# A change to a kernel

A Trainium2 kernel in raw Bass. Each change is traced through the code before it is run; then its result is given, and at the end why.

## The inputs

The reference program's inputs, by name, type and shape:

~~~text
L0_attn_a_hidden_states: float32 [8, 512, 256]
L0_attn_a_xp_mu: float32 [256]
L0_attn_a_xp_W1: float32 [160, 256]
L0_attn_a_xp_W2: float32 [256, 160]
L0_attn_a_x_bias: float32 [5, 256]
L0_attn_a_r_W: float32 [512, 256]
L0_attn_a_w_A: float32 [64, 256]
L0_attn_a_w_B: float32 [512, 64]
L0_attn_a_w_b: float32 [512]
L0_attn_a_k_W: float32 [512, 256]
L0_attn_a_v_W: float32 [256, 256]
L0_attn_a_g_A: float32 [64, 256]
L0_attn_a_g_B: float32 [256, 64]
L0_attn_a_g_b: float32 [256]
L0_attn_a_bonus: float32 [4, 128]
L0_attn_a_gn_w: float32 [256]
L0_attn_a_gn_b: float32 [256]
L0_attn_a_o_W: float32 [256, 256]
L0_attn_b_ln1_g: float32 [256]
L0_attn_b_ln1_b: float32 [256]
L0_attn_b_Wqkv: float32 [256, 768]
L0_attn_b_bqkv: float32 [768]
L0_attn_b_Wo: float32 [256, 256]
L0_attn_b_bo: float32 [256]
L0_attn_b_ln2_g: float32 [256]
L0_attn_b_ln2_b: float32 [256]
L0_attn_b_W1: float32 [256, 1024]
L0_attn_b_b1: float32 [1024]
L0_attn_b_W2: float32 [1024, 256]
L0_attn_b_b2: float32 [256]
L0_ffn_W_exp: float32 [256, 1024]
L0_ffn_b_exp: float32 [1024]
L0_ffn_up_weights: float32 [10, 512, 2, 2]
L0_ffn_up_bias: float32 [1024]
L0_ffn_down_weights: float32 [10, 512, 2, 2]
L0_ffn_W_con: float32 [1024, 256]
L0_ffn_b_con: float32 [256]
L0_ffn_down_bias: float32 [256]
~~~

## The kernel

This version passes the check below. Parts that the changes do not touch are left out, as marked.

~~~python
from contextlib import ExitStack
import numpy as np
import concourse.bass as bass
from concourse import mybir
F32 = mybir.dt.float32
F32R = mybir.dt.float32r
BF16 = mybir.dt.bfloat16
U16 = mybir.dt.uint16
ALU = mybir.AluOpType
ACT = mybir.ActivationFunctionType
AX_X = mybir.AxisListType.X
P = 128
B, T, D = 8, 512, 256
NT = T // P
NC = D // P
H, DK, DV = 4, 128, 64
LR = 64
NMIX, RMIX = 5, 32
NH, HD = 16, 16
HG = 4
NG = NH // HG
FF = 1024
NF = FF // P
EPS = 1e-5
STAGES = 10
LOW = 7
LEVELS = [0, 1, 2, 4, 8, 16, 32, 64]
MIX_ORDER = [1, 2, 0, 3, 4]
AHEAD = [[0, 1], [2], [3], []]
HT = T // 2
RING = 6
NEG = -1e30
COLS = {}
# ... lines 34 to 39 left out
NCOLS = _at
def psum_order():
    o = [("zt", "A", 0), ("zt", "A", 1), ("xl", 0), ("xl", 1)]
    def project(n):
        if n == 1:
            return [("wa",)] + [("w", h) for h in range(H)]
        if n == 2:
            return [("k", h) for h in range(H)]
        if n == 0:
            return [("r", h) for h in range(H)]
        if n == 3:
            return [("v", t) for t in range(2)]
        return [("ga",)] + [("g", c) for c in range(NC)]
# ... lines 53 to 60 left out
    def ffn(tag):
        return ([key for hf in range(2)
                 for key in [("zt", tag, hf)] + [("up", tag, hf, m) for m in range(NF // 2)]]
                + [("dn", tag, t) for t in range(2)])
# ... lines 65 to 86 left out
def hybrid_kernel(nc, io, out):
# ... lines 88 to 93 left out
    with ExitStack() as ctx:
        def sb(name, shape, dt=F32):
            return ctx.enter_context(nc.sbuf_tensor(name, shape, dt))
        class Sem:
            def __init__(self, name, per):
                self.h = ctx.enter_context(nc.semaphore(name))
                self.name, self.per, self.made = name, per, 0
        sems = []
        def sem(name, per=0):
            s = Sem(name, per)
            sems.append(s)
            return s
        def one(s):
            s.made += 1
            return s.h, 1
# ... lines 109 to 119 left out
        wup = sb("w_up", [P, NC, FF])
        wdn = sb("w_down", [P, NF, D])
# ... lines 122 to 128 left out
        upb = sb("up_bias", [P, NF])
# ... lines 130 to 133 left out
        ident = sb("ident", [P, P])
# ... lines 135 to 146 left out
        delta = sb("delta", [P, NC, T])
# ... lines 148 to 155 left out
        dec = sb("decay", [P, H, T])
        dtree = sb("decay_blocks", [P, H, T])
# ... lines 158 to 162 left out
        gate = sb("gate", [P, NC, T])
# ... lines 164 to 171 left out
        NPT = 3
# ... lines 173 to 186 left out
        ring = [ctx.enter_context(nc.psum_tensor(f"ring{i}", [P, T], F32)) for i in range(RING)]
        obank = [ctx.enter_context(nc.psum_tensor(f"attn_out{i}", [P, T], F32)) for i in range(2)]
        wload = sem("weights_loaded")
# ... lines 190 to 278 left out
        consts = sem("constants_set")
        bl_in = sem("butterfly_tile_in")
        bl_cols = sem("butterfly_cols")
        bl_diag = sem("butterfly_diag")
        bl_mat = sem("butterfly_matrix")
        bl_mm = [sem("butterfly_mm_up"), sem("butterfly_mm_down")]
        bl_ev = [sem("butterfly_evac_up"), sem("butterfly_evac_down")]
        bh_t = sem("butterfly_high_same")
        bh_s = sem("butterfly_high")
        bt_mm = sem("w_up_turned")
        bt_ev = sem("w_up_copied")
        pre = sem("biases_ready")
        seeded = sem("seeded")
        flat = big[:, :, :].rearrange("p a t -> p (a t)")
        UW = D + 1
        y_up = flat[:, 0:NF * UW].rearrange("p (t n) -> p t n", t=NF)
        y_up2 = flat[:, NF * UW:2 * NF * UW].rearrange("p (t n) -> p t n", t=NF)
        dflat = mix[:, :, :, :].rearrange("p a c t -> p (a c t)")
        y_dn = flat[:, 2 * NF * UW:2 * NF * UW + NF * D].rearrange("p (t n) -> p t n", t=NF)
        masks_in = flat[:, 2 * NF * UW + NF * D:2 * NF * UW + NF * D + (3 + len(LEVELS)) * P]
        bw = dflat[:, 0:3 * 2 * NF * STAGES].rearrange("p (k w t s) -> p k w t s", k=3, w=2, t=NF)
        perm = dflat[:, 512:512 + LOW * P].rearrange("p (s n) -> p s n", s=LOW)
        bcol = dflat[:, 1408:1408 + 6 * STAGES].rearrange("p (k w s) -> p k w s", k=3, w=2)
        diag = dflat[:, 1536:1536 + 4 * P].rearrange("p (r n) -> p r n", r=4)
        bmat = dflat[:, 2048:2048 + 4 * P].rearrange("p (r n) -> p r n", r=4)
        ystep = v[:, :, :].rearrange("p a b -> p (a b)")[:, 0:4 * D].rearrange("p (r n) -> p r n", r=4)
        scratch = delta[:, :, :].rearrange("p c t -> p (c t)")
        y_st = [scratch[:, 0:2 * UW].rearrange("p (r n) -> p r n", r=2), ystep[:, 0:2, :]]
        tmp_h = scratch[:, 2 * UW:3 * UW]
        bdn = scores[:, :, :, :].rearrange("p h c n -> p (h c n)")[:, 0:NF * D].rearrange("p (t n) -> p t n", t=NF)
        def col(name, i=0):
            return cols[:, COLS[name] + i:COLS[name] + i + 1]
        block = ctx.enter_context(nc.Block())
        dflt = io
        small_loads = [
            (cols[:, :], dflt["cols"]), (ident[:, :], dflt["ident"]), (perm, dflt["perm"]),
            (masks_in, dflt["masks"].rearrange("p s n -> p (s n)")), (bw, dflt["bw"]), (y_dn, dflt["w_con"].rearrange("(t p) n -> p t n", p=P)),
        ]
        def chunked(a):
            return a.rearrange("(c p) n -> p c n", p=P)
# ... lines 319 to 329 left out
        ]
        for tile, name in ((bias_f, "b_con"), (xb[:, 0, :], "down_b"), (bias_o, "bo"), (bias_m, "b2"),
                           (bias_v, "bv")):
            dst = tile[:, :] if name != "down_b" else tile
            loads.append((dst, dflt[name].rearrange("(a n) -> a n", a=1).to_broadcast([P, D])))
        N_SMALL, N_LOADS = len(small_loads), len(loads)
        w_up_dram = dflt["w_exp_t"].rearrange("(t p) n -> t p n", p=P)
        x_dram = dflt["x"].rearrange("b (t p) d -> b p t d", p=P)
        out_dram = out.rearrange("b (t p) d -> b p t d", p=P)
        @block.sync
        def _(sp):
            for dst, src in small_loads:
                sp.dma_start(dst, src).then_inc(wload.h, 16)
            with sp.Fori(0, NF) as t:
                sp.wait_ge(bl_ev[0].h, t * LOW + 1)
                sp.dma_start(y_st[0][:, 0, :], w_up_dram[t]).then_inc(bl_in.h, 16)
            sp.dma_start(x2[:, :, :], x_dram[0]).then_inc(x_in.h, 16)
            sp.sem_inc(x_saved.h, 1)
            with sp.Fori(0, B) as it:
                sp.wait_ge(z_ready.h, it * z_ready.per + 4 * NT)
                sp.sem_inc(sp_gate.h, 1)
                sp.wait_ge(xs_step.h, it * xs_step.per + 1)
                sp.sem_inc(sp_gate.h, 1)
                sp.dma_start(x2[:, :, :], x_dram[it + 1]).then_inc(x_in.h, 16)
                sp.wait_ge(x_ready.h, it * x_ready.per + 8)
                sp.sem_inc(sp_gate.h, 1)
                sp.dma_start(out_dram[it], x[:, :, :]).then_inc(x_out.h, 16)
                sp.wait_ge(x_out.h, it * 16 + 16)
                sp.sem_inc(sp_gate.h, 1)
                sp.sem_inc(x_saved.h, 1)
        @block.gpsimd
        def _(pool):
            for n, (dst, src) in enumerate(loads):
                pool.dma_start(dst, src).then_inc(pre.h, 16)
            nc.gpsimd.memset(zt[:, :, :], 0.0).then_inc(*one(consts))
            nc.gpsimd.memset(scores[:, :, :, :], 0.0).then_inc(*one(consts))
            nc.gpsimd.memset(maxes[:, :, :, :], 0.0).then_inc(*one(consts))
            nc.gpsimd.memset(vaug[:, :, :, :], 1.0).then_inc(*one(consts))
            nc.gpsimd.memset(gat[:, :], 1.0).then_inc(*one(consts))
            nc.gpsimd.memset(power[:, 0, :], EPS).then_inc(*one(consts))
            nc.gpsimd.memset(power[:, 1, :], -0.5).then_inc(*one(consts))
            pool.wait_ge(pre.h, 16 * N_LOADS)
            nc.gpsimd.tensor_tensor(bias_f[:, :], bias_f[:, :], xb[:, 0, :], ALU.add).then_inc(*one(consts))
            pool.wait_ge(consts.h, 8)
            for hf in range(2):
                pool.wait_ge(lns.h, NT * (hf + 1))
                r = rstd[:, 0, 2 * hf:2 * hf + 2]
                nc.gpsimd.tensor_tensor(r, mv[:, 2 * hf:2 * hf + 2, 1], power[:, 0, 2 * hf:2 * hf + 2],
                                        ALU.add).then_inc(*one(rs_step))
                pool.wait_ge(rs_step.h, hf + 1)
                nc.gpsimd.tensor_tensor(r, r, power[:, 1, 2 * hf:2 * hf + 2], ALU.pow).then_inc(rs_ready.h, 1)
            pool.wait_ge(bt_ev.h, NC * NF)
            with pool.Fori(0, B) as it:
                def after(s, k):
                    return s.h, it * s.per + k
                def bank_full(key):
                    return after(full[bank_of[key]], use_of[key] + 1)
                def rsqrt(ready, var, dst, lo, hi):
                    pool.wait_ge(*ready)
                    r = rstd[:, dst, lo:hi]
                    nc.gpsimd.tensor_tensor(r, var[:, lo:hi], power[:, 0, lo:hi], ALU.add).then_inc(*one(rs_step))
                    pool.wait_ge(*after(rs_step, rs_step.made))
                    nc.gpsimd.tensor_tensor(r, r, power[:, 1, lo:hi], ALU.pow).then_inc(*one(rs_ready))
                def norm_half(layer, hf):
                    rsqrt(after(lns, layer * 2 * NT + NT * (hf + 1)), mv[:, :, 1], 0, 2 * hf, 2 * hf + 2)
                for a, n in enumerate(MIX_ORDER):
                    for c in range(NC):
                        pool.wait_ge(*after(mixd_ready, a * NC + c + 1))
                        nc.gpsimd.tensor_tensor(mix[:, a % 3, c, :], mix[:, a % 3, c, :], zt[:, c, 1:T + 1],
                                                ALU.add).then_inc(*one(mix_ready))
                for h in range(H):
                    pool.wait_ge(*after(qf_ready, h + 1))
                    pool.sem_inc(pool_gate.h, 1)
                    nc.gpsimd.tensor_scalar(qu[:, h, :], qf[:, h, :], col("bonus", h), None,
                                            ALU.mult).then_inc(*one(qu_ready))
                for lv in range(1, 8):
                    if lv == 1:
                        pool.wait_ge(*after(dec_ready, H))
                    else:
                        pool.wait_ge(*after(tree_ready, lv - 1))
                    pairs = dblk[lv - 1].rearrange("p h (m two) -> p h m two", two=2)
                    nc.gpsimd.tensor_tensor(dblk[lv], pairs[:, :, :, 0], pairs[:, :, :, 1],
                                            ALU.mult).then_inc(*one(tree_ready))
                pool.wait_ge(*after(tree_ready, 7))
                for lv in range(1, 8):
                    s = LEVELS[lv]
                    for h in range(H):
                        pool.wait_ge(*bank_full(("A", lv, h)))
                        if lv > 1:
                            pool.wait_ge(*after(kg_level, (lv - 2) * H + h + 1))
                        kv = kg[:, h, :].rearrange("p (m two s) -> p m two s", two=2, s=s)[:, :, 0, :]
                        dv = dblk[lv - 1][:, h, :].rearrange("p (m two) -> p m two", two=2)[:, :, 1]
                        nc.gpsimd.tensor_tensor(kv, kv, dv.unsqueeze(2).to_broadcast([P, T // (2 * s), s]),
                                                ALU.mult).then_inc(*one(kg_level))
                rsqrt(after(gstat, 2 * NT), mv[:, :, 1], 0, 0, NT)
                for c in range(NC):
                    pool.wait_ge(*after(oaff_ready, c + 1))
                    pool.wait_ge(*after(gate_ready, c + 1))
                    nc.gpsimd.tensor_tensor(ogate[:, c, :], ogate[:, c, :], gate[:, c, :],
                                            ALU.mult).then_inc(*one(og_ready))
                def plus(out_, a_, bias):
                    return nc.gpsimd.tensor_tensor(out_, a_, bias[:, :].unsqueeze(1).to_broadcast([P, NT, D]),
                                                   ALU.add)
                norm_half(1, 0)
                norm_half(1, 1)
                pool.wait_ge(*after(x_ready, 2))
                plus(xb[:, :, :], x[:, :, :], bias_f).then_inc(*one(xb_ready))
                for hf in range(2):
                    norm_half(2, hf)
                    rsqrt(after(lnb, 2 * hf + 2), rstd[:, 1, :], 2, 2 * hf, 2 * hf + 2)
                pool.wait_ge(*after(z_ready, 3 * NT))
                pool.wait_ge(*after(x_ready, 4))
                plus(xb[:, :, :], z[:, :, :], bias_o).then_inc(*one(xb_ready))
                for t in range(NG):
                    for i, src in enumerate((qp, kp)):
                        pool.wait_ge(*after(qp_ready, 2 * t + i + 1))
                        if t >= 2:
                            pool.wait_ge(*bank_full(("S", t - 2, HG - 1, 2)))
                        pool.sem_inc(pool_gate.h, 1)
                        nc.gpsimd.tensor_copy(rqk[:, t % 2, i, :], src[:, t, :]).then_inc(*one(rqk_ready))
                norm_half(3, 0)
                norm_half(3, 1)
                pool.wait_ge(*after(x2_ready, 2))
                nc.gpsimd.tensor_tensor(xb[:, :, :], x[:, :, :], x2[:, :, :], ALU.add).then_inc(*one(xs_step))
                pool.wait_ge(*after(xs_step, 1))
                plus(xb[:, :, :], xb[:, :, :], bias_m).then_inc(*one(xb_ready))
                norm_half(4, 0)
                norm_half(4, 1)
                pool.wait_ge(*after(x_ready, 6))
                plus(xb[:, :, :], x[:, :, :], bias_f).then_inc(*one(xb_ready))
                norm_half(5, 0)
                norm_half(5, 1)
        rs_step.made -= 2
        @block.scalar
        def _(act):
            with act.Fori(0, NF) as t:
                act.wait_ge(bl_cols.h, t + 1)
                for s in range(LOW):
                    n = t * (2 * LOW) + 2 * s
                    act.wait_ge(bl_mat.h, n + 1)
                    nc.scalar.activation(diag[:, (2 * s) % 4, :], ident[:, :], ACT.Copy,
                                         scale=bcol[:, 0, 0, s:s + 1]).then_inc(bl_diag.h, 1)
                    act.wait_ge(bl_mat.h, n + 2)
                    nc.scalar.activation(diag[:, (2 * s + 1) % 4, :], ident[:, :], ACT.Copy,
                                         scale=bcol[:, 0, 1, LOW - 1 - s:LOW - s]).then_inc(bl_diag.h, 1)
                    act.wait_ge(bl_mm[0].h, t * LOW + s + 1)
                    if s < LOW - 1:
                        nc.scalar.activation(y_st[0][:, (s + 1) % 2, :], ring[s % 2][:, 0:UW],
                                             ACT.Copy).then_inc(bl_ev[0].h, 1)
                    else:
                        nc.scalar.activation(y_up[:, bass.ds(t, 1), :], ring[s % 2][:, 0:UW].unsqueeze(1),
                                             ACT.Copy).then_inc(bl_ev[0].h, 1)
            for m in range(NF):
                for c in range(NC):
                    n = m * NC + c
                    act.wait_ge(bt_mm.h, n + 1)
                    nc.scalar.activation(wup[:, c, m * P:(m + 1) * P], ring[n % 4][:, 0:P],
                                         ACT.Copy).then_inc(*one(bt_ev))
            act.wait_ge(pre.h, 16 * N_LOADS)
            with act.Fori(0, B) as it:
                def after(s, k):
                    return s.h, it * s.per + k
                def bank_full(key):
                    return after(full[bank_of[key]], use_of[key] + 1)
                def bank(key):
                    return ring[bank_of[key]]
                def turned(tag, hf, scale=None, bias=None):
                    key = ("zt", tag, hf)
                    act.wait_ge(*bank_full(key))
                    ps = bank(key)[:, :].rearrange("p (c t) -> p c t", c=NC)
                    dst = zt[:, :, 1 + hf * HT:1 + (hf + 1) * HT]
# ... lines 501 to 506 left out
                    ins.then_inc(*one(zt_ready))
                def evac(key, dst, done, func=ACT.Copy, rows=P, **kw):
                    act.wait_ge(*bank_full(key))
                    nc.scalar.activation(dst, bank(key)[0:rows, :], func, **kw).then_inc(*one(done))
                turned("A", 0)
                turned("A", 1)
# ... lines 513 to 515 left out
                for h in range(H):
                    evac(("w", h), dec[:, h, :], ew_ready, ACT.Exp, bias=col("w_b", h))
                    act.wait_ge(*after(ew_ready, h + 1))
                    nc.scalar.activation(dec[:, h, :], dec[:, h, :], ACT.Exp, scale=-1.0).then_inc(*one(dec_ready))
                for h in range(H):
                    evac(("k", h), kg[:, h, :], kg_ready)
# ... lines 522 to 526 left out
                for c in range(NC):
                    act.wait_ge(*bank_full(("g", c)))
                    nc.scalar.activation(gtanh[:, c, :], bank(("g", c))[:, :], ACT.Tanh,
                                         scale=0.5).then_inc(*one(gt_ready))
# ... lines 531 to 538 left out
                def ffn_half(tag, hf, bias, *affine):
                    turned(tag, hf, *affine)
                    for m2 in range(NF // 2):
                        key = ("up", tag, hf, m2)
                        act.wait_ge(*bank_full(key))
                        for a in range(2):
                            m = 2 * m2 + a
                            ins = nc.scalar.activation(gelu[:, m, hf * HT:(hf + 1) * HT],
                                                       bank(key)[:, a * HT:(a + 1) * HT], ACT.Gelu, bias=bias(m))
                        ins.then_inc(*one(gelu_ready))
                for hf in range(2):
                    ffn_half("F", hf, lambda m: upb[:, m:m + 1])
                for hf in range(2):
                    act.wait_ge(*after(rs_ready, 7 + 2 * hf))
                    for t in (2 * hf, 2 * hf + 1):
                        act.wait_ge(*after(z_ready, 2 * NT + t + 1))
                        nc.scalar.activation(z2[:, t, :], z[:, t, :], ACT.Copy,
                                             scale=rstd[:, 2, t:t + 1]).then_inc(*one(z2_ready))
                    turned("B", hf, "ln1_g", "ln1_b")
                for t in range(NG):
                    evac(("qf", t), qp[:, t, :], qp_ready)
                    evac(("kf", t), kp[:, t, :], qp_ready, ACT.Identity, bias=col("minus_row"))
                def weighted(t):
                    act.wait_ge(*after(pt_used, HG * (t + 1)))
                    if t >= 2:
                        act.wait_ge(*after(attn_ready, t - 1))
                    nc.scalar.activation(osum[:, t % 2, :], obank[t % 2][:, :], ACT.Copy) \
                        .then_inc(*one(osum_ready))
                for t in range(NG):
                    for g in range(HG):
                        n = t * HG + g
                        if n >= NPT:
                            act.wait_ge(*after(pt_used, n - NPT + 1))
                        for i, (lo, hi) in enumerate(((0, 512), (512, 1024), (1024, 1280))):
                            key = ("ST", t, g, i)
                            act.wait_ge(*bank_full(key))
                            nc.scalar.activation(pt[:, n % NPT, lo:hi], bank(key)[:, 0:hi - lo], ACT.Exp,
                                                 scale=HD ** -0.5).then_inc(*one(pt_ready))
                        if g == 0 and t >= 1:
                            weighted(t - 1)
                weighted(NG - 1)
                for hf in range(2):
                    ffn_half("M", hf, lambda m: col("b1", m), "ln2_g", "ln2_b")
                for hf in range(2):
                    ffn_half("G", hf, lambda m: upb[:, m:m + 1])
        @block.vector
        def _(dve):
            for i in range(3):
                dve.sem_inc(bl_mat.h, 1)
            dve.wait_ge(wload.h, 16 * N_SMALL)
            nc.vector.tensor_copy(masks[:, :, :].rearrange("p s n -> p (s n)"), masks_in).then_inc(*one(seeded))
            high = [0]
            def high_stage(src, dst, width, which, kind, s):
                m = 1 << (s - LOW)
                for t in range(NF):
                    if high[0] >= 1:
                        dve.wait_ge(bh_s.h, high[0])
                    high[0] += 1
                    nc.vector.tensor_scalar(tmp_h[:, 0:width], src[:, t, 0:width], bw[:, 0, which, t, s:s + 1], None,
                                            ALU.mult).then_inc(bh_t.h, 1)
                    dve.wait_ge(bh_t.h, high[0])
                    nc.vector.scalar_tensor_tensor(out=dst[:, t, 0:width], in0=src[:, t ^ m, 0:width],
                                                   scalar=bw[:, kind, which, t, s:s + 1], in1=tmp_h[:, 0:width],
                                                   op0=ALU.mult, op1=ALU.add).then_inc(bh_s.h, 1)
            dn_tmp = y_up
            dn_cur = y_dn
            for s in range(STAGES - 1, LOW - 1, -1):
                nxt = {STAGES - 1: dn_tmp, STAGES - 2: y_dn, LOW: bdn}[s]
                if s == LOW:
                    dve.wait_ge(consts.h, 2)
                high_stage(dn_cur, nxt, D, 1, 2, s)
                dn_cur = nxt
            dve.wait_ge(bh_s.h, high[0])
            HDN = high[0]
            dve.sem_inc(bl_ev[0].h, 1)
            with dve.Fori(0, NF) as t:
                nc.vector.tensor_copy(bcol.rearrange("p k w s -> p (k w) s"),
                                      bw.rearrange("p k w t s -> p (k w) t s")[:, :, bass.ds(t, 1), :]
                                      .rearrange("p k t s -> p k (t s)")).then_inc(bl_cols.h, 1)
                dve.wait_ge(bl_cols.h, t + 1)
                for s in range(LOW):
                    for w in range(2):
                        n = 2 * s + w
                        st = s if w == 0 else LOW - 1 - s
                        dve.wait_ge(bl_diag.h, t * 2 * LOW + n + 1)
                        if w == 0:
                            if s >= 2:
                                dve.wait_ge(bl_mm[0].h, t * LOW + s - 1)
                        nc.vector.scalar_tensor_tensor(out=bmat[:, n % 4, :], in0=perm[:, st, :],
                                                       scalar=bcol[:, 2 if w == 0 else 1, w, st:st + 1],
                                                       in1=diag[:, n % 4, :], op0=ALU.mult,
                                                       op1=ALU.add).then_inc(bl_mat.h, 1)
                    dve.wait_ge(bl_mm[1].h, t * LOW + s + 1)
                    if s < LOW - 1:
                        nc.vector.tensor_copy(y_st[1][:, (s + 1) % 2, :],
                                              ring[2 + s % 2][:, 0:D]).then_inc(bl_ev[1].h, 1)
                    else:
                        nc.vector.tensor_copy(wdn[:, bass.ds(t, 1), :],
                                              ring[2 + s % 2][:, 0:D].unsqueeze(1)).then_inc(bl_ev[1].h, 1)
            dve.wait_ge(bl_ev[0].h, NF * LOW + 1)
            high_stage(y_up, y_up2, UW, 0, 1, LOW)
            high_stage(y_up2, y_up, UW, 0, 1, LOW + 1)
            high_stage(y_up, y_up2, UW, 0, 1, LOW + 2)
            dve.wait_ge(bh_s.h, high[0])
            for m in range(NF):
                ins = nc.vector.tensor_tensor(upb[:, m:m + 1], y_up2[:, m, D:UW], col("up_b", m), ALU.add)
            ins.then_inc(*one(seeded))
            dve.wait_ge(bt_ev.h, NC * NF)
            dve.wait_ge(consts.h, 8)
            dve.wait_ge(pre.h, 16 * N_LOADS)
            dve.wait_ge(x_in.h, 16)
            for hf in range(2):
                for t in (2 * hf, 2 * hf + 1):
                    nc.vector.bn_stats(stats[:, t, :], x2[:, t, :]).then_inc(lns.h, 1)
                dve.wait_ge(lns.h, NT * hf + 2)
                for t in (2 * hf, 2 * hf + 1):
                    nc.vector.bn_aggr(mv[:, t, :], stats[:, t, :]).then_inc(lns.h, 1)
                dve.wait_ge(rs_ready.h, hf + 1)
                for t in (2 * hf, 2 * hf + 1):
                    nc.vector.tensor_scalar(z[:, t, :], x2[:, t, :], mv[:, t, 0:1], rstd[:, 0, t:t + 1],
                                            ALU.subtract, ALU.mult).then_inc(z_ready.h, 1)
            with dve.Fori(0, B) as it:
                def after(s, k):
                    return s.h, it * s.per + k
                def bank_full(key):
                    return after(full[bank_of[key]], use_of[key] + 1)
                def bank(key):
                    return ring[bank_of[key]]
                def norm_half(layer, hf, src, ready):
# ... lines 668 to 674 left out
                    for t in tiles:
                        nc.vector.bn_aggr(mv[:, t, :], stats[:, t, :]).then_inc(*one(lns))
                    dve.wait_ge(*after(rs_ready, (1, 4, 6, 10, 12, 14)[layer] + hf * (2 if layer == 2 else 1)))
                    for t in tiles:
                        nc.vector.tensor_scalar(z[:, t, :], src[:, t, :], mv[:, t, 0:1], rstd[:, 0, t:t + 1],
                                                ALU.subtract, ALU.mult).then_inc(*one(z_ready))
                    if layer == 2:
                        sl = slice(2 * hf, 2 * hf + 2)
                        nc.vector.tensor_tensor(rstd[:, 1, sl], rstd[:, 0, sl], rstd[:, 0, sl],
                                                ALU.mult).then_inc(*one(lnb))
                        dve.wait_ge(*after(lnb, 2 * hf + 1))
                        nc.vector.tensor_tensor(rstd[:, 1, sl], rstd[:, 1, sl], mv[:, sl, 1],
                                                ALU.mult).then_inc(*one(lnb))
                def add_back(key, t, res, dst, done):
                    dve.wait_ge(*bank_full(key))
                    nc.vector.tensor_tensor(dst[:, 2 * t:2 * t + 2, :].rearrange("p a b -> p (a b)"), bank(key)[:, :],
                                            res[:, 2 * t:2 * t + 2, :].rearrange("p a b -> p (a b)"),
                                            ALU.add).then_inc(*one(done))
                def values(t):
                    dve.wait_ge(*bank_full(("vb", t)))
                    for a in range(2):
                        ins = nc.vector.tensor_tensor(
                            vaug[:, 2 * t + a, :, 0:HD],
                            bank(("vb", t))[:, a * D:(a + 1) * D].rearrange("p (h d) -> p h d", d=HD),
                            bias_v[:, :].rearrange("p (h d) -> p h d", d=HD), ALU.add)
                    ins.then_inc(*one(vaug_ready))
# ... lines 701 to 809 left out
                def normalised(t):
                    dve.wait_ge(*bank_full(("den", t)))
                    if t >= 2:
                        dve.wait_ge(*after(attn_ready, t - 1))
                    nc.vector.reciprocal(rden[:, t % 2, :], bank(("den", t))[:, :]).then_inc(*one(rden_ready))
                    dve.wait_ge(*after(rden_ready, t + 1))
                    nc.vector.tensor_tensor(attn_t[:, t, :], osum[:, t % 2, :], rden[:, t % 2, :], ALU.mult) \
                        .then_inc(*one(attn_ready))
                def shift(t):
                    dve.wait_ge(*bank_full(("mt", t)))
                    nc.vector.tensor_tensor(qp[:, t, :], bank(("mt", t))[:, :], qp[:, t, :],
                                            ALU.add).then_inc(*one(qm_ready))
                for g in range(HG):
                    row_max(0, g)
# ... lines 824 to 845 left out
                dve.wait_ge(*after(xb_ready, 4))
                for t in range(2):
                    add_back(("dn", "G", t), t, xb, x, x_ready)
        @block.tensor
        def _(pe):
            mm = nc.tensor.matmul
            with pe.Fori(0, NF) as t:
                for s in range(LOW):
                    pe.wait_ge(bl_mat.h, t * 2 * LOW + 2 * s + 3 + 1)
                    if s == 0:
                        pe.wait_ge(bl_in.h, t * 16 + 16)
                    pe.wait_ge(bl_ev[0].h, t * LOW + s + 1)
                    mm(ring[s % 2][:, 0:UW], bmat[:, (2 * s) % 4, :], y_st[0][:, s % 2, :], start=True,
                       stop=True).then_inc(bl_mm[0].h, 1)
                    pe.wait_ge(bl_mat.h, t * 2 * LOW + 2 * s + 3 + 2)
                    if s:
                        pe.wait_ge(bl_ev[1].h, t * LOW + s)
                        src = y_st[1][:, s % 2, :]
                    else:
                        src = bdn[:, bass.ds(t, 1), :].rearrange("p a n -> p (a n)")
                    mm(ring[2 + s % 2][:, 0:D], bmat[:, (2 * s + 1) % 4, :], src, start=True,
                       stop=True).then_inc(bl_mm[1].h, 1)
            pe.wait_ge(bh_s.h, 2 * 3 * NF)
            for m in range(NF):
                for c in range(NC):
                    n = m * NC + c
                    if n >= 4:
                        pe.wait_ge(bt_ev.h, n - 3)
                    nc.tensor.transpose(ring[n % 4][:, 0:P], y_up2[:, m, c * P:(c + 1) * P],
                                        ident[:, :]).then_inc(*one(bt_mm))
            pe.wait_ge(seeded.h, 2)
            pe.wait_ge(pre.h, 16 * N_LOADS)
            pe.wait_ge(consts.h, 8)
            with pe.Fori(0, B) as it:
                def after(s, k):
                    return s.h, it * s.per + k
# ... lines 882 to 897 left out
                def filled(key):
                    return one(full[bank_of[key]])
                def turn(tag, hf, src, ready):
                    ps = take(("zt", tag, hf))
                    for a in range(2):
                        t = 2 * hf + a
                        pe.wait_ge(*ready(t))
                        for c in range(NC):
                            ins = nc.tensor.transpose(ps[:, c * HT + a * P:c * HT + (a + 1) * P],
                                                      src[:, t, c * P:(c + 1) * P], ident[:, :])
                    ins.then_inc(*filled(("zt", tag, hf)))
                def dense(key, w, lo, hi, src, rows=P):
                    ps = take(key)
                    for c in range(NC):
                        ins = mm(ps[0:hi - lo, :], w[:, c, lo:hi], src[:, c, :], start=(c == 0), stop=(c == NC - 1))
                    ins.then_inc(*filled(key))
                def dense_rows(keys, src, w, nk):
                    for key in keys:
                        t2 = key[-1]
                        ps = take(key)
                        for t in range(2):
                            tok = (2 * t2 + t) * P
                            for c in range(nk):
                                ins = mm(ps[:, t * D:(t + 1) * D], src[:, c, tok:tok + P], w[:, c, :],
                                         start=(c == 0), stop=(c == nk - 1))
                        ins.then_inc(*filled(key))
# ... lines 924 to 929 left out
                def low_rank(a, n):
                    pe.wait_ge(*after(xl_ready, 1 if n < 4 else 2))
                    for c in range(NC):
                        ps = take(("x5", n, c))
                        if n < 4:
                            ins = mm(ps[:, :], w2a[32 * n:32 * n + 32, c * P:(c + 1) * P], xl0[32 * n:32 * n + 32, :],
                                     start=True, stop=True)
                        else:
                            ins = mm(ps[:, :], w2b[:, c * P:(c + 1) * P], xl1[:, :], start=True, stop=True)
                        ins.then_inc(*filled(("x5", n, c)))
# ... lines 940 to 1083 left out
                def pv(t, g):
                    n = t * HG + g
                    if g == 0 and t >= 2:
                        pe.wait_ge(*after(osum_ready, t - 1))
                    pe.wait_ge(*after(pt_ready, 3 * n + 3))
                    base = {0: 0, 1: 512, 3: 896, 2: 1024}
                    for jt in range(NT):
                        ins = mm(obank[t % 2][32 * g:32 * g + 32, jt * P:T], vaug[:, jt, n, :],
                                 pt[:, n % NPT, base[jt]:base[jt] + T - jt * P], start=(jt == 0), stop=(jt == NT - 1))
                    ins.then_inc(*one(pt_used))
                def spread_sums(t):
                    pe.wait_ge(*after(osum_ready, t + 1))
                    ps = take(("den", t))
                    mm(ps[:, :], den_row[:, :], osum[:, t % 2, :], start=True, stop=True) \
                        .then_inc(*filled(("den", t)))
                def turn_maxima(t):
                    pe.wait_ge(*after(maxs, 4 * HG * (t + 1)))
                    ps = take(("mt", t))
                    for qt in range(NT):
                        ins = nc.tensor.transpose(ps[:, qt * P:(qt + 1) * P], maxes[:, t % 2, qt, :], ident[:, :])
                    ins.then_inc(*filled(("mt", t)))
# ... lines 1105 to 1133 left out
def layouts(i):
    def c(a):
        return np.ascontiguousarray(a)
    def tiles(a, n):
        return a.reshape(n, P).T
# ... lines 1139 to 1150 left out
    src = np.array([h * HD + d if r == 0 else h * HD + (d + HD // 2) % HD
                    for h in range(NH) for r in range(2) for d in range(HD)])
# ... lines 1153 to 1170 left out
    for kind in range(3):
        for name in ("up_weights", "down_weights"):
            w = i[Fn + name]
            byst = []
            for s in range(STAGES):
                S = 1 << s
# ... lines 1177 to 1191 left out
    o["rope"] = c(np.tile(np.concatenate([np.cos(ang), np.sin(ang) * sign], 0).astype(f), (HG, 1)))
# ... lines 1193 to 1198 left out
def kernel(**inputs):
    import concourse.bacc as _bacc
    from concourse.bass_utils import run_bass_kernel_spmd as _run
    nc = _bacc.Bacc("TRN2", target_bir_lowering=False, num_devices=1)
    arrays, io = {}, {}
    for name, a in layouts(inputs).items():
        arrays[f"in_{name}"] = np.ascontiguousarray(a)
        io[name] = nc.dram_tensor(f"in_{name}", a.shape, mybir.dt.from_np(a.dtype), kind="ExternalInput").ap()
    out = nc.dram_tensor("out", (B, T, D), F32, kind="ExternalOutput").ap()
    hybrid_kernel(nc, io, out)
    r = _run(nc, [arrays], core_ids=[0])
    return r.results[0]["out"]
~~~

## The check

Each version is built for the chip and then run in the instruction-level simulator with its race detector on. The run must end, and the outputs must be finite and agree with the reference within bounds. A version can fail by a data race, a semaphore race, a deadlock, NaN or inf, wrong values, a read of memory that it has not written, or a refusal by the build. The simulator fills memory that was never written with NaN and refuses most reads of bytes that still belong to an earlier tile.

## Change 1, to the kernel above

~~~diff
--- before.py
+++ after.py
@@ -298,14 +298,26 @@
         masks_in = flat[:, 2 * NF * UW + NF * D:2 * NF * UW + NF * D + (3 + len(LEVELS)) * P]
         bw = dflat[:, 0:3 * 2 * NF * STAGES].rearrange("p (k w t s) -> p k w t s", k=3, w=2, t=NF)
         perm = dflat[:, 512:512 + LOW * P].rearrange("p (s n) -> p s n", s=LOW)
-        bcol = dflat[:, 1408:1408 + 6 * STAGES].rearrange("p (k w s) -> p k w s", k=3, w=2)
-        diag = dflat[:, 1536:1536 + 4 * P].rearrange("p (r n) -> p r n", r=4)
-        bmat = dflat[:, 2048:2048 + 4 * P].rearrange("p (r n) -> p r n", r=4)
-        ystep = v[:, :, :].rearrange("p a b -> p (a b)")[:, 0:4 * D].rearrange("p (r n) -> p r n", r=4)
-        scratch = delta[:, :, :].rearrange("p c t -> p (c t)")
-        y_st = [scratch[:, 0:2 * UW].rearrange("p (r n) -> p r n", r=2), ystep[:, 0:2, :]]
-        tmp_h = scratch[:, 2 * UW:3 * UW]
+        bcol = dflat[:, 1408:1408 + 12 * STAGES].rearrange("p (k w j s) -> p k w j s", k=3, w=2, j=2)
+        NSLOT = 8
+        diag = gate[:, :, :].rearrange("p c t -> p (c t)").rearrange("p (r n) -> p r n", r=NSLOT)
+        bmat = x[:, :, :].rearrange("p a d -> p (a d)").rearrange("p (r n) -> p r n", r=NSLOT)
+        y_st = [dec[:, :, :].rearrange("p h t -> p (h t)")[:, 0:4 * UW].rearrange("p (j r n) -> p j r n", j=2, r=2),
+                dtree[:, :, :].rearrange("p h t -> p (h t)")[:, 0:4 * D].rearrange("p (j r n) -> p j r n", j=2, r=2)]
+        NTMP = 3
+        tmp_h = dtree[:, :, :].rearrange("p h t -> p (h t)")[:, 4 * D:4 * D + NTMP * UW] \
+            .rearrange("p (r n) -> p r n", r=NTMP)
+        down_stages = [(y_dn, y_up, D, 1, 2, STAGES - 1), (y_up, y_dn, D, 1, 2, STAGES - 2)]
+        up_stages = [(y_up, y_up2, UW, 0, 1, LOW), (y_up2, y_up, UW, 0, 1, LOW + 1), (y_up, y_up2, UW, 0, 1, LOW + 2)]
+        fold_banks = ring + obank
         bdn = scores[:, :, :, :].rearrange("p h c n -> p (h c n)")[:, 0:NF * D].rearrange("p (t n) -> p t n", t=NF)
+        down_stages.append((y_dn, bdn, D, 1, 2, LOW))
+        N_DOWN, N_UP = len(down_stages) * NF, len(up_stages) * NF
+        N_TURN = NC * NF * P // T
+        def chain_count(t, s, w, j):
+            return t * 4 * LOW + 4 * s + 2 * w + j + 1
+        def step_count(t, s, j):
+            return t * 2 * LOW + 2 * s + j + 1
         def col(name, i=0):
             return cols[:, COLS[name] + i:COLS[name] + i + 1]
         block = ctx.enter_context(nc.Block())
@@ -333,16 +345,14 @@
             dst = tile[:, :] if name != "down_b" else tile
             loads.append((dst, dflt[name].rearrange("(a n) -> a n", a=1).to_broadcast([P, D])))
         N_SMALL, N_LOADS = len(small_loads), len(loads)
-        w_up_dram = dflt["w_exp_t"].rearrange("(t p) n -> t p n", p=P)
+        w_up_dram = dflt["w_exp_t"].rearrange("(t p) n -> p t n", p=P)
         x_dram = dflt["x"].rearrange("b (t p) d -> b p t d", p=P)
         out_dram = out.rearrange("b (t p) d -> b p t d", p=P)
         @block.sync
         def _(sp):
             for dst, src in small_loads:
                 sp.dma_start(dst, src).then_inc(wload.h, 16)
-            with sp.Fori(0, NF) as t:
-                sp.wait_ge(bl_ev[0].h, t * LOW + 1)
-                sp.dma_start(y_st[0][:, 0, :], w_up_dram[t]).then_inc(bl_in.h, 16)
+            sp.dma_start(y_up2, w_up_dram).then_inc(bl_in.h, 16)
             sp.dma_start(x2[:, :, :], x_dram[0]).then_inc(x_in.h, 16)
             sp.sem_inc(x_saved.h, 1)
             with sp.Fori(0, B) as it:
@@ -378,7 +388,7 @@
                                         ALU.add).then_inc(*one(rs_step))
                 pool.wait_ge(rs_step.h, hf + 1)
                 nc.gpsimd.tensor_tensor(r, r, power[:, 1, 2 * hf:2 * hf + 2], ALU.pow).then_inc(rs_ready.h, 1)
-            pool.wait_ge(bt_ev.h, NC * NF)
+            pool.wait_ge(bt_ev.h, N_TURN)
             with pool.Fori(0, B) as it:
                 def after(s, k):
                     return s.h, it * s.per + k
@@ -462,29 +472,45 @@
         rs_step.made -= 2
         @block.scalar
         def _(act):
-            with act.Fori(0, NF) as t:
+            def high_stages(first, stages):
+                n = first
+                for src, dst, width, which, kind, s in stages:
+                    for t in range(NF):
+                        if n >= NTMP:
+                            act.wait_ge(bh_s.h, n - NTMP + 1)
+                        nc.scalar.activation(tmp_h[:, n % NTMP, 0:width], src[:, t, 0:width], ACT.Copy,
+                                             scale=bw[:, 0, which, t, s:s + 1]).then_inc(bh_t.h, 1)
+                        n += 1
+            act.wait_ge(wload.h, 16 * N_SMALL)
+            high_stages(0, down_stages)
+            with act.Fori(0, NF // 2) as t:
+                def diagonals(s):
+                    for w in range(2):
+                        for j in range(2):
+                            if s >= 2:
+                                act.wait_ge(bl_mat.h, chain_count(t, s - 2, w, j))
+                            st = s if w == 0 else LOW - 1 - s
+                            nc.scalar.activation(diag[:, (4 * s + 2 * w + j) % NSLOT, :], ident[:, :], ACT.Copy,
+                                                 scale=bcol[:, 0, w, j, st:st + 1]).then_inc(bl_diag.h, 1)
                 act.wait_ge(bl_cols.h, t + 1)
+                diagonals(0)
                 for s in range(LOW):
-                    n = t * (2 * LOW) + 2 * s
-                    act.wait_ge(bl_mat.h, n + 1)
-                    nc.scalar.activation(diag[:, (2 * s) % 4, :], ident[:, :], ACT.Copy,
-                                         scale=bcol[:, 0, 0, s:s + 1]).then_inc(bl_diag.h, 1)
-                    act.wait_ge(bl_mat.h, n + 2)
-                    nc.scalar.activation(diag[:, (2 * s + 1) % 4, :], ident[:, :], ACT.Copy,
-                                         scale=bcol[:, 0, 1, LOW - 1 - s:LOW - s]).then_inc(bl_diag.h, 1)
-                    act.wait_ge(bl_mm[0].h, t * LOW + s + 1)
-                    if s < LOW - 1:
-                        nc.scalar.activation(y_st[0][:, (s + 1) % 2, :], ring[s % 2][:, 0:UW],
-                                             ACT.Copy).then_inc(bl_ev[0].h, 1)
-                    else:
-                        nc.scalar.activation(y_up[:, bass.ds(t, 1), :], ring[s % 2][:, 0:UW].unsqueeze(1),
-                                             ACT.Copy).then_inc(bl_ev[0].h, 1)
-            for m in range(NF):
-                for c in range(NC):
-                    n = m * NC + c
-                    act.wait_ge(bt_mm.h, n + 1)
-                    nc.scalar.activation(wup[:, c, m * P:(m + 1) * P], ring[n % 4][:, 0:P],
-                                         ACT.Copy).then_inc(*one(bt_ev))
+                    if s + 1 < LOW:
+                        diagonals(s + 1)
+                    for j in range(2):
+                        act.wait_ge(bl_mm[0].h, step_count(t, s, j))
+                        ps = fold_banks[2 * j + s % 2][:, 0:UW]
+                        if s < LOW - 1:
+                            nc.scalar.activation(y_st[0][:, j, (s + 1) % 2, :], ps, ACT.Copy).then_inc(bl_ev[0].h, 1)
+                        else:
+                            nc.scalar.activation(y_up[:, bass.ds(t * 2 + j, 1), :], ps.unsqueeze(1),
+                                                 ACT.Copy).then_inc(bl_ev[0].h, 1)
+            act.wait_ge(bl_ev[0].h, NF * LOW + 1)
+            high_stages(N_DOWN, up_stages)
+            for n in range(N_TURN):
+                act.wait_ge(bt_mm.h, n + 1)
+                c, q = n % NC, n // NC
+                nc.scalar.activation(wup[:, c, q * T:(q + 1) * T], ring[n][:, :], ACT.Copy).then_inc(*one(bt_ev))
             act.wait_ge(pre.h, 16 * N_LOADS)
             with act.Fori(0, B) as it:
                 def after(s, k):
@@ -583,69 +609,56 @@
                     ffn_half("G", hf, lambda m: upb[:, m:m + 1])
         @block.vector
         def _(dve):
-            for i in range(3):
-                dve.sem_inc(bl_mat.h, 1)
             dve.wait_ge(wload.h, 16 * N_SMALL)
             nc.vector.tensor_copy(masks[:, :, :].rearrange("p s n -> p (s n)"), masks_in).then_inc(*one(seeded))
-            high = [0]
-            def high_stage(src, dst, width, which, kind, s):
-                m = 1 << (s - LOW)
-                for t in range(NF):
-                    if high[0] >= 1:
-                        dve.wait_ge(bh_s.h, high[0])
-                    high[0] += 1
-                    nc.vector.tensor_scalar(tmp_h[:, 0:width], src[:, t, 0:width], bw[:, 0, which, t, s:s + 1], None,
-                                            ALU.mult).then_inc(bh_t.h, 1)
-                    dve.wait_ge(bh_t.h, high[0])
-                    nc.vector.scalar_tensor_tensor(out=dst[:, t, 0:width], in0=src[:, t ^ m, 0:width],
-                                                   scalar=bw[:, kind, which, t, s:s + 1], in1=tmp_h[:, 0:width],
-                                                   op0=ALU.mult, op1=ALU.add).then_inc(bh_s.h, 1)
-            dn_tmp = y_up
-            dn_cur = y_dn
-            for s in range(STAGES - 1, LOW - 1, -1):
-                nxt = {STAGES - 1: dn_tmp, STAGES - 2: y_dn, LOW: bdn}[s]
-                if s == LOW:
-                    dve.wait_ge(consts.h, 2)
-                high_stage(dn_cur, nxt, D, 1, 2, s)
-                dn_cur = nxt
-            dve.wait_ge(bh_s.h, high[0])
-            HDN = high[0]
-            dve.sem_inc(bl_ev[0].h, 1)
-            with dve.Fori(0, NF) as t:
-                nc.vector.tensor_copy(bcol.rearrange("p k w s -> p (k w) s"),
-                                      bw.rearrange("p k w t s -> p (k w) t s")[:, :, bass.ds(t, 1), :]
+            def high_stages(first, stages):
+                n = first
+                for src, dst, width, which, kind, s in stages:
+                    if dst is bdn:
+                        dve.wait_ge(consts.h, 2)
+                    for t in range(NF):
+                        if t == 0 and n > first:
+                            dve.wait_ge(bh_s.h, n)
+                        dve.wait_ge(bh_t.h, n + 1)
+                        nc.vector.scalar_tensor_tensor(out=dst[:, t, 0:width], in0=src[:, t ^ (1 << (s - LOW)), 0:width],
+                                                       scalar=bw[:, kind, which, t, s:s + 1],
+                                                       in1=tmp_h[:, n % NTMP, 0:width], op0=ALU.mult,
+                                                       op1=ALU.add).then_inc(bh_s.h, 1)
+                        n += 1
+            high_stages(0, down_stages)
+            dve.wait_ge(bh_s.h, N_DOWN)
+            for w in range(2):
+                dve.sem_inc(bl_ev[w].h, 1)
+            with dve.Fori(0, NF // 2) as t:
+                def matrices(s):
+                    for w in range(2):
+                        st = s if w == 0 else LOW - 1 - s
+                        for j in range(2):
+                            dve.wait_ge(bl_diag.h, chain_count(t, s, w, j))
+                            if s >= 2:
+                                dve.wait_ge(bl_mm[w].h, step_count(t, s - 2, j))
+                            slot = (4 * s + 2 * w + j) % NSLOT
+                            nc.vector.scalar_tensor_tensor(out=bmat[:, slot, :], in0=perm[:, st, :],
+                                                           scalar=bcol[:, 2 if w == 0 else 1, w, j, st:st + 1],
+                                                           in1=diag[:, slot, :], op0=ALU.mult,
+                                                           op1=ALU.add).then_inc(bl_mat.h, 1)
+                nc.vector.tensor_copy(bcol.rearrange("p k w j s -> p (k w) (j s)"),
+                                      bw.rearrange("p k w t s -> p (k w) t s")[:, :, bass.ds(t * 2, 2), :]
                                       .rearrange("p k t s -> p k (t s)")).then_inc(bl_cols.h, 1)
                 dve.wait_ge(bl_cols.h, t + 1)
+                matrices(0)
                 for s in range(LOW):
-                    for w in range(2):
-                        n = 2 * s + w
-                        st = s if w == 0 else LOW - 1 - s
-                        dve.wait_ge(bl_diag.h, t * 2 * LOW + n + 1)
-                        if w == 0:
-                            if s >= 2:
-                                dve.wait_ge(bl_mm[0].h, t * LOW + s - 1)
-                        nc.vector.scalar_tensor_tensor(out=bmat[:, n % 4, :], in0=perm[:, st, :],
-                                                       scalar=bcol[:, 2 if w == 0 else 1, w, st:st + 1],
-                                                       in1=diag[:, n % 4, :], op0=ALU.mult,
-                                                       op1=ALU.add).then_inc(bl_mat.h, 1)
-                    dve.wait_ge(bl_mm[1].h, t * LOW + s + 1)
-                    if s < LOW - 1:
-                        nc.vector.tensor_copy(y_st[1][:, (s + 1) % 2, :],
-                                              ring[2 + s % 2][:, 0:D]).then_inc(bl_ev[1].h, 1)
-                    else:
-                        nc.vector.tensor_copy(wdn[:, bass.ds(t, 1), :],
-                                              ring[2 + s % 2][:, 0:D].unsqueeze(1)).then_inc(bl_ev[1].h, 1)
-            dve.wait_ge(bl_ev[0].h, NF * LOW + 1)
-            high_stage(y_up, y_up2, UW, 0, 1, LOW)
-            high_stage(y_up2, y_up, UW, 0, 1, LOW + 1)
-            high_stage(y_up, y_up2, UW, 0, 1, LOW + 2)
-            dve.wait_ge(bh_s.h, high[0])
-            for m in range(NF):
-                ins = nc.vector.tensor_tensor(upb[:, m:m + 1], y_up2[:, m, D:UW], col("up_b", m), ALU.add)
-            ins.then_inc(*one(seeded))
-            dve.wait_ge(bt_ev.h, NC * NF)
-            dve.wait_ge(consts.h, 8)
-            dve.wait_ge(pre.h, 16 * N_LOADS)
+                    if s + 1 < LOW:
+                        matrices(s + 1)
+                    for j in range(2):
+                        dve.wait_ge(bl_mm[1].h, step_count(t, s, j))
+                        ps = fold_banks[4 + 2 * j + s % 2][:, 0:D]
+                        if s < LOW - 1:
+                            nc.vector.tensor_copy(y_st[1][:, j, (s + 1) % 2, :], ps).then_inc(bl_ev[1].h, 1)
+                        else:
+                            nc.vector.tensor_copy(wdn[:, bass.ds(t * 2 + j, 1), :],
+                                                  ps.unsqueeze(1)).then_inc(bl_ev[1].h, 1)
+                dve.wait_ge(bl_mm[0].h, step_count(t, LOW - 1, 1))
             dve.wait_ge(x_in.h, 16)
             for hf in range(2):
                 for t in (2 * hf, 2 * hf + 1):
@@ -657,6 +670,15 @@
                 for t in (2 * hf, 2 * hf + 1):
                     nc.vector.tensor_scalar(z[:, t, :], x2[:, t, :], mv[:, t, 0:1], rstd[:, 0, t:t + 1],
                                             ALU.subtract, ALU.mult).then_inc(z_ready.h, 1)
+            dve.wait_ge(bl_ev[0].h, NF * LOW + 1)
+            high_stages(N_DOWN, up_stages)
+            dve.wait_ge(bh_s.h, N_DOWN + N_UP)
+            for m in range(NF):
+                ins = nc.vector.tensor_tensor(upb[:, m:m + 1], y_up2[:, m, D:UW], col("up_b", m), ALU.add)
+            ins.then_inc(*one(seeded))
+            dve.wait_ge(bt_ev.h, N_TURN)
+            dve.wait_ge(consts.h, 8)
+            dve.wait_ge(pre.h, 16 * N_LOADS)
             with dve.Fori(0, B) as it:
                 def after(s, k):
                     return s.h, it * s.per + k
@@ -849,30 +871,29 @@
         @block.tensor
         def _(pe):
             mm = nc.tensor.matmul
-            with pe.Fori(0, NF) as t:
+            pe.wait_ge(bl_in.h, 16)
+            with pe.Fori(0, NF // 2) as t:
                 for s in range(LOW):
-                    pe.wait_ge(bl_mat.h, t * 2 * LOW + 2 * s + 3 + 1)
-                    if s == 0:
-                        pe.wait_ge(bl_in.h, t * 16 + 16)
-                    pe.wait_ge(bl_ev[0].h, t * LOW + s + 1)
-                    mm(ring[s % 2][:, 0:UW], bmat[:, (2 * s) % 4, :], y_st[0][:, s % 2, :], start=True,
-                       stop=True).then_inc(bl_mm[0].h, 1)
-                    pe.wait_ge(bl_mat.h, t * 2 * LOW + 2 * s + 3 + 2)
-                    if s:
-                        pe.wait_ge(bl_ev[1].h, t * LOW + s)
-                        src = y_st[1][:, s % 2, :]
-                    else:
-                        src = bdn[:, bass.ds(t, 1), :].rearrange("p a n -> p (a n)")
-                    mm(ring[2 + s % 2][:, 0:D], bmat[:, (2 * s + 1) % 4, :], src, start=True,
-                       stop=True).then_inc(bl_mm[1].h, 1)
-            pe.wait_ge(bh_s.h, 2 * 3 * NF)
-            for m in range(NF):
-                for c in range(NC):
-                    n = m * NC + c
-                    if n >= 4:
-                        pe.wait_ge(bt_ev.h, n - 3)
-                    nc.tensor.transpose(ring[n % 4][:, 0:P], y_up2[:, m, c * P:(c + 1) * P],
-                                        ident[:, :]).then_inc(*one(bt_mm))
+                    for w in range(2):
+                        for j in range(2):
+                            pe.wait_ge(bl_mat.h, chain_count(t, s, w, j))
+                            pe.wait_ge(bl_ev[w].h, t * 2 * LOW + 1 if s == 0 else step_count(t, s - 1, j) + 1)
+                            if s == 0:
+                                src = (y_up2 if w == 0 else bdn)[:, bass.ds(t * 2 + j, 1), :] \
+                                    .rearrange("p a n -> p (a n)")
+                            else:
+                                src = y_st[w][:, j, s % 2, :]
+                            mm(fold_banks[4 * w + 2 * j + s % 2][:, 0:(UW, D)[w]],
+                               bmat[:, (4 * s + 2 * w + j) % NSLOT, :], src, start=True,
+                               stop=True).then_inc(bl_mm[w].h, 1)
+            pe.wait_ge(bh_s.h, N_DOWN + N_UP)
+            for n in range(N_TURN):
+                c, q = n % NC, n // NC
+                for m in range(T // P):
+                    ins = nc.tensor.transpose(ring[n][:, m * P:(m + 1) * P],
+                                              y_up2[:, q * (T // P) + m, c * P:(c + 1) * P], ident[:, :])
+                ins.then_inc(*one(bt_mm))
+            pe.wait_ge(bt_ev.h, N_TURN)
             pe.wait_ge(seeded.h, 2)
             pe.wait_ge(pre.h, 16 * N_LOADS)
             pe.wait_ge(consts.h, 8)
~~~

### Trace

1. Hunks in order.
 - Views: `bcol` grows to 12*STAGES; `diag` moves to `gate`, `bmat` to `x`, `y_st` to `dec` and `dtree`, and `tmp_h` becomes three slots in `dtree`. Stage lists, `fold_banks` and the two count helpers are new.
 - Sync: eight `y_st` loads become one DMA into `y_up2`.
 - GpSimd: the `bt_ev` wait becomes `N_TURN`.
 - Scalar: takes the first product of each high stage; the fold runs two tiles per trip; four wide evacuations fill `wup`.
 - Vector: new `high_stages` and `matrices`; the first layer norm moves ahead of the up stages.
 - Tensor: the fold covers w and j on eight banks; four transposes go into each bank; a `bt_ev` wait is added.

2. View bounds. `perm` ends at 512+896 = 1408; `bcol` ends at 1408+120 = 1528, below `diag`'s old start of 1536. `gate` holds 2*512 = 1024 = 8*128. `x` is viewed as `"p a d -> p (a d)"`; its shape line is left out, but `plus(xb, x, ...)` broadcasts over NT, D, so 1024 again. `dec` needs 4*257 = 1028 of 2048. `dtree` needs 1024 + 771 = 1795 of 2048, and its two parts are disjoint. No tensor is added, so space does not grow.

3. Is `y_up2` free when the DMA lands at the very start? The down stages touch `y_dn`, `y_up`, `bdn`, `tmp_h` and `bw` only, and `masks_in` lies after `y_dn`. Source rows are `(t p) n -> p t n` with n = UW = 257, as the old tile load required. The first reader is PE behind `pe.wait_ge(bl_in.h, 16)`, the full count of one DMA on its own semaphore. The x2 load now also starts early; only x2's own name is printed for those bytes. The Trainium skill's DMA page requires the full 16, and DVE waits `x_in` at 16.

4. High stages, down, NF = 8, N_DOWN = 24. ACT writes slot n%3 after `bh_s >= n-2`, so DVE step n-3, the slot's last reader, is done. At n = 8 ACT reads `y_up[:, 0]`, written by DVE at n = 0; the wait is for 6. At n = 8+t the wait is t+6, at least t+1. At n = 16+t the read of `y_dn[:, t]` needs step 8+t, and the wait is 14+t. All hold.

5. Can DVE overwrite a source still being read? At stage starts it waits `bh_s >= n`, so all its partner reads are finished; `bh_t >= n+1` at each t means ACT has finished reading index t two stages or one stage earlier. DVE's partner read `t ^ m` at t = 0 is covered by the same stage wait. `bdn` is written after `consts >= 2`, past the `scores` memset. Closed without remainder.

6. Fold counts. Per trip of two tiles: 28 diagonals, 28 matrices, and 14 matmuls per w. `chain_count` gives 28t+4s+2w+j+1, and both ACT and DVE emit in w, j order. `step_count` gives 14t+2s+j+1. `bl_ev[w]` starts at 1 from DVE's `sem_inc`, so PE waits 14t+1 at s = 0 and 14t+2(s-1)+j+2 afterwards, exactly the evacuation of (s-1, j). The seed increment cannot be confused with ACT's: ACT's first evacuation needs `bl_mm[0]`, and PE's first matmul needs the seed. The old three `bl_mat` seeds disappear together with the +3 offsets.

7. Does it stall? t = 0: ACT emits diagonals 0 and 1 freely. DVE makes matrices 0 and 1, then waits `bl_mm[1]` for s = 0. PE runs s = 0 on w0 and w1 with seeds of 1. ACT evacuates s = 0 after its matmul, then needs matrices of s = 0 for diagonals(2). DVE evacuates, then matrices(2) needs diagonals(2) and matmuls of s = 0. PE's s = 1 needs only matrices(1) and both evacuations of s = 0. In the middle, s = 3: DVE has issued matrices(4) after the s = 2 matmuls and evacuation, so nothing points forward. At s = 6 no further matrices are asked for. At t = 3 the last `step_count(3, 6, 1)` is 56, matching 56 matmuls per w.

8. Slots across trips. Slot (4s+2w+j)%8 repeats every two s, and the waits name s-2. At a wrap, s = 6 used slots 0..3 and s = 5 used 4..7. Could next-trip matrices(0) and (1) run over a live `bmat`? DVE ends a trip with `bl_mm[1]` at s = 6 and the added `dve.wait_ge(bl_mm[0].h, step_count(t, LOW - 1, 1))`; both exist. ACT's new diagonals sit behind `bl_cols >= t+1`, issued after those waits. `bcol` rewriting is safe from ACT because DVE waited on every `bl_diag`; its own reads are covered through `bl_mat` and `bl_mm`. The copy shapes are both 6 by 20, and (t s) is contiguous for two t.

9. Banks. w0 uses ring 0..3, w1 uses ring 4, 5 and both obanks, one bank per (w, j, s%2). The matmul at s reuses the bank of s-2, whose evacuation precedes the awaited s-1 on the same in-order engine. `y_st` slot (s+1)%2 was read by matmul s-1, and the evacuation waits for matmul s. The PSUM page's collision rule is per bank and quadrant; ACT and DVE read different banks from those PE is writing.

10. `y_up[t*2+j]` is overwritten by ACT at s = 6 long after down stage 8 read it. PE reads `y_up2` only at s = 0. Both are closed by `bl_ev[0] >= 57` on ACT and DVE before the up stages; the count is 1 + 56.

11. Moved layer norm. It needs GpSimd's `power`, behind `consts >= 8` there, and writes `stats`, `mv`, `z`. Pool's helper depends only on loads and memsets, so no cycle with the fold forms. Whether z or stats shares bytes with `big` rests on left-out definitions; the printed views show no such sharing.

12. Up stages: n runs 24..47. At n = 24 the wait of 22 holds. At n = 32+t ACT reads `y_up2[:, t]` from step 24+t, with wait 30+t. PE waits for 48. N_TURN = 2*8*128/512 = 4: n = 0..3 gives c = n%2, q = n//2, four transposes of m = 4q..4q+3 filling 512 columns of ring[n]. ACT copies to `wup[:, c, q*512:(q+1)*512]`, the same places as before. These transposes do not accumulate.

13. Hand-over to the main loop. PE waits `bt_ev` 4 and `seeded` 2, after DVE's last `tmp_h` and `bmat` use. ACT's later `dec` write waits on PE. The obank data left by the fold is replaced since pv starts each quadrant with a full-width `start=(jt == 0)`. The hidden loads might target a borrowed tile, but their list is left out, so nothing is claimed.

14. Operands: SBUF scale columns on Copy, fp32 matmuls of 257 columns inside a bank, and all SBUF pairs starting at partition 0. Legal.

15. No fault was found. The riskiest new access is `bmat` in `x` across a trip boundary, closed by the DVE wait on `bl_mm[1]` at the trip's end. The remaining doubt is aliasing in unprinted definitions. The forecast is a pass.

Verdict before the run: it passes the check (chance of passing: 86 in 100).

### Result

The version passed the check.

## Why change 1 passed

A near version failed with a data race:

~~~text
PsumBankConflict: PSUM bank conflict (core 0): Activation READ(ring0) and the earlier PE WRITE(ring0) both use PSUM bank 0, partitions 0-31, and nothing orders them: the earlier instruction is PE instruction #132 and engine Activation is only synchronized with PE instructions through #116.
Prior Instruction I-2824 :  PE Matmult out=[dt.float32@ring0_set+384:[[512, 128], [1, 128]]] in=[dt.float32@ident_set:[[128, 128], [1, 128]], dt.float32@z_set+384:[[1024, 128], [1, 128]]] start_tensor_calc=True stop_tensor_calc=True is_transpose=True tile_size=(128, 128) tile_position=(0, 0)  update:S[bank_full0]++1
[cut]
~~~

From that version to this one:

~~~diff
--- before.py
+++ after.py
@@ -894,4 +894,5 @@
                                               y_up2[:, q * (T // P) + m, c * P:(c + 1) * P], ident[:, :])
                 ins.then_inc(*one(bt_mm))
+            pe.wait_ge(bt_ev.h, N_TURN)
             pe.wait_ge(seeded.h, 2)
             pe.wait_ge(pre.h, 16 * N_LOADS)
~~~

The fragile place is the hand-over of `ring[0]` to `ring[3]` from the w_up turn to the main loop. The old kernel ran the first layer norm after `dve.wait_ge(bt_ev.h, NC * NF)`, so z existed only once every evacuation was done. That likely held PE back through `pe.wait_ge(*ready(t))` (the call is left out). The change computes z before the up stages. The other PE waits, on `seeded`, `pre` and `consts`, do not depend on the ACT copies.

What keeps order is `pe.wait_ge(bt_ev.h, N_TURN)`: four increments, one per copy into `wup`. The near version lacks only that line. Its message shows PE transposing `z_set+384` into `ring0_set+384`, the a = 1, c = 1 piece of `turn` (256 + 128), while Activation reads ring0.

The fold makes 4 * 28 = 112 matmuls and each turn four transposes. Counting these alone, #116 ends turn n = 0 and #132 is the fourth z transpose (112 + 16 + 4). So the reader is likely the n = 0 copy, released by `bt_mm` 1.

The rule, from the message and the PSUM page, is that accesses by two engines to one bank and quadrant must be ordered. On a chip, a collision or z data in `wup` is possible; not run.

The trace in hindsight. The forecast was right, but its reasons missed the main risk. Step 13 quotes "PE waits `bt_ev` 4" yet ties it to `tmp_h` and `bmat`, never to ring 0 to 3. Step 11 saw the layer norm move without noticing that PE lost its order behind the copies.

False: step 11, "depends only on loads and memsets": Pool also waits `lns.h` at 4 and 8 from DVE, which supplies them before its `rs_ready` waits, so there is still no cycle. Step 10, "PE reads `y_up2` only at s = 0": the 16 turn transposes read it too, after `bh_s` 48.

The numbers in the other steps recount. Steps 3, 11 and 13 left aliasing in unprinted definitions open; the pass settles that for the checker.

To carry over. When a producer is moved ahead of a wait, list which other engines were ordered by that wait only through the producer's data. Check that each gets its own wait before it reuses a PSUM bank that is still being evacuated.
